# A change to a kernel

A Trainium2 kernel in raw Bass. Each change is traced through the code before it is run; then its result is given, and at the end why.

## The inputs

From the reference program:

~~~python
kernel_name = 'mk_decoder_preln_d2_seqx_r8_0bd736'
~~~

The reference program's inputs, by name, type and shape:

~~~text
x: float32 [16, 256, 128]
ctx_512: float32 [16, 64, 64]
L0_attn_in_proj_w: float32 [512, 128]
L0_attn_conv_w: float32 [256, 1, 4]
L0_attn_conv_b: float32 [256]
L0_attn_x_proj_w: float32 [40, 256]
L0_attn_dt_proj_w: float32 [256, 8]
L0_attn_dt_proj_b: float32 [256]
L0_attn_A_log: float32 [256, 16]
L0_attn_D: float32 [256]
L0_attn_out_proj_w: float32 [128, 256]
L0_attn_gate_w: float32 [8, 128]
L0_attn_w1: float32 [8, 512, 128]
L0_attn_w2: float32 [8, 128, 512]
L0_xattn_Wk: float32 [128, 128]
L0_xattn_bk: float32 [128]
L0_xattn_Wq: float32 [128, 128]
L0_xattn_bq: float32 [128]
L0_xattn_Wv: float32 [128, 128]
L0_xattn_bv: float32 [128]
L0_xattn_Wck: float32 [64, 128]
L0_xattn_bck: float32 [128]
L0_xattn_Wcq: float32 [128, 128]
L0_xattn_bcq: float32 [128]
L0_xattn_Wcv: float32 [64, 128]
L0_xattn_bcv: float32 [128]
L0_xattn_Wp: float32 [128, 128]
L0_xattn_bp: float32 [128]
L0_ffn_clip_x: float32 [1]
L0_ffn_clip_down: float32 [1]
L0_ffn_w_gate: float32 [352, 128]
L0_ffn_w_up: float32 [352, 128]
L0_ffn_w_down: float32 [128, 352]
L1_attn_w_in: float32 [128, 128]
L1_attn_w_out: float32 [128, 128]
L1_attn_w_gate: float32 [128, 128]
L1_attn_b_gate: float32 [128]
L1_attn_log_decay: float32 [64]
L1_attn_frequency: float32 [64]
L1_attn_coupling: float32 [4, 16, 16]
L1_attn_w_mlp1: float32 [512, 128]
L1_attn_b_mlp1: float32 [512]
L1_attn_w_mlp2: float32 [128, 512]
L1_attn_b_mlp2: float32 [128]
L1_attn_ln1_g: float32 [128]
L1_attn_ln1_b: float32 [128]
L1_attn_ln2_g: float32 [128]
L1_attn_ln2_b: float32 [128]
L1_xattn_ln1_g: float32 [128]
L1_xattn_ln1_b: float32 [128]
L1_xattn_ln2_g: float32 [128]
L1_xattn_ln2_b: float32 [128]
L1_xattn_a1_wq: float32 [16, 128, 32]
L1_xattn_a1_wk: float32 [16, 128, 32]
L1_xattn_a1_wv: float32 [16, 128, 32]
L1_xattn_a1_li1_w: float32 [512, 128]
L1_xattn_a1_li1_b: float32 [128]
L1_xattn_a1_lnx_g: float32 [128]
L1_xattn_a1_lnx_b: float32 [128]
L1_xattn_a1_lny_g: float32 [128]
L1_xattn_a1_lny_b: float32 [128]
L1_xattn_a1_ln3_g: float32 [128]
L1_xattn_a1_ln3_b: float32 [128]
L1_xattn_a1_li2_w: float32 [128, 512]
L1_xattn_a1_li2_b: float32 [512]
L1_xattn_a1_li3_w: float32 [512, 128]
L1_xattn_a1_li3_b: float32 [128]
L1_xattn_a2_wq: float32 [16, 128, 32]
L1_xattn_a2_wk: float32 [16, 64, 32]
L1_xattn_a2_wv: float32 [16, 64, 32]
L1_xattn_a2_li1_w: float32 [512, 128]
L1_xattn_a2_li1_b: float32 [128]
L1_xattn_a2_lnx_g: float32 [128]
L1_xattn_a2_lnx_b: float32 [128]
L1_xattn_a2_lny_g: float32 [64]
L1_xattn_a2_lny_b: float32 [64]
L1_xattn_a2_ln3_g: float32 [128]
L1_xattn_a2_ln3_b: float32 [128]
L1_xattn_a2_li2_w: float32 [128, 512]
L1_xattn_a2_li2_b: float32 [512]
L1_xattn_a2_li3_w: float32 [512, 128]
L1_xattn_a2_li3_b: float32 [128]
L1_ffn_Wr: float32 [8, 128]
L1_ffn_W1: float32 [8, 512, 128]
L1_ffn_W2: float32 [8, 128, 256]
~~~

## The kernel

This version passes the check below. Parts that the changes do not touch are left out, as marked.

~~~python
import itertools
import math
from contextlib import ExitStack
import concourse.bass as bass
from concourse import mybir
F32 = mybir.dt.float32
BF16 = mybir.dt.bfloat16
I32 = mybir.dt.int32
U32 = mybir.dt.uint32
ACT = mybir.ActivationFunctionType
ALU = mybir.AluOpType
AX_X = mybir.AxisListType.X
P = 128
NB, L = 16, 256
NT = NB * L // P
TB = L // P
C = 128
# ... lines 18 to 34 left out
        self.eng, self.sem = eng, sem
# ... lines 36 to 76 left out
    def sem(self, name):
        self.sems.append(self.nc.alloc_semaphore(name=self.prefix + name))
        return self.sems[-1]
def load_all(sp, sem, pairs):
    for dst, src in pairs:
        sp.dma_start(dst, src).then_inc(sem, 16)
    return 16 * len(pairs)
class Norm:
# ... lines 85 to 88 left out
        self.power = sc.sb(tag + "power", [P, tiles, 1])
        self.var = sc.sb(tag + "var", [P, tiles, 1])
        self.cell = sc.sb(tag + "cell", [P, 2])
# ... lines 92 to 94 left out
    def setup(self, pool):
        pool.memset(self.power[:], -0.5).then_inc(self.power_ready, 1)
        pool.memset(self.cell[:], 0.0).then_inc(self.power_ready, 1)
        pool.wait_ge(self.power_ready, 2)
    def root(self, nc, pool, turn):
        pool.wait_ge(self.var_ready, turn + 1)
        nc.gpsimd.tensor_tensor(self.rstd[:], self.var[:], self.power[:], ALU.pow).then_inc(self.rstd_ready, 1)
# ... lines 102 to 120 left out
def keep_busy(nc, out, ident, times):
    for i in range(times):
        nc.tensor.matmul(out, ident[:], ident[:], start=True, stop=True)
# ... lines 124 to 151 left out
class Routed:
    def __init__(self, sc, late, ring=NT):
# ... lines 154 to 162 left out
    def send(self, nc, xs, i):
        landed = self.sent if i < NT - self.late else self.late_sent
        for k, row in enumerate((self.first[:, i, :], self.second[:, i % self.ring, :])):
            nc.gpsimd.indirect_dma_start(xs, bass.IndirectOffsetOnAxis(self.idx[:, k, i:i + 1], 0), row, None).then_inc(landed, 16)
class Tiles:
# ... lines 168 to 170 left out
    def __init__(self, nc, sc, ident, dram, tag, glu, store, xres, rt, w, xin, xT, act, y, back, hidP, turnP, yP, final=None):
        self.late = rt.late
        self.early = 24 - rt.late
        self.nc, self.ident, self.dram, self.tag, self.glu, self.xres, self.rt = nc, ident, dram, tag, glu, xres, rt
# ... lines 175 to 181 left out
        self.to = [sc.sb(f"m_to{s}", [P, self.R], U32) for s in range(self.B)]
        self.spill = sc.sb("m_spill", [P, self.B, self.R])
        self.spilled, self.turned, self.xT_ready, self.hidden, self.gated, self.acted, self.summed, self.scaled = (
            sc.sem("m_" + n) for n in ("spilled", "turned", "xT_ready", "hidden", "gated", "acted", "summed", "scaled"))
        self.step, self.added, self.stored = sc.sem("m_step"), sc.sem("m_added"), sc.sem("m_stored")
        self.came = [sc.sem(f"m_came{s}") for s in range(self.B)]
# ... lines 188 to 192 left out
    def load(self, sp, j):
        s = j % self.B
        wait(sp, self.scaled, j - self.B + 1)
        r = sp.value_load(self.rt.map_row[0:1, j:j + 1], min_val=0, max_val=self.E * CAP + self.E * self.W - self.W)
        sp.dma_start(self.xin[s], self.xs[bass.ds(r, self.W), :].rearrange("(p r) c -> p r c", p=P)).then_inc(self.came[s], 16)
        e = sp.value_load(self.rt.map_own[0:1, j:j + 1], min_val=0, max_val=self.E - 1)
        sp.dma_start(self.w[s], self.dram[self.tag + "w"][:, bass.ds(e, 1), :].rearrange("p e n -> p (e n)")
                     ).then_inc(self.came[s], 16)
    def loads(self, sp):
        sp.wait_ge(self.rt.map_ready, 2)
        sp.wait_ge(self.rt.sent, 16 * 2 * (NT - self.late))
        for j in range(self.early):
            self.load(sp, j)
        sp.wait_ge(self.rt.map_ready, 4)
        sp.wait_ge(self.rt.late_sent, 16 * 2 * self.late)
        for j in range(self.early, self.J):
            self.load(sp, j)
# ... lines 210 to 221 left out
    def setup(self, pool):
# ... lines 223 to 230 left out
    def start(self, ve):
        self.st = Steps(ve, self.step)
        ve.wait_ge(self.spilled, 1)
    def turn_in(self, ve, j):
        ve.wait_ge(self.turned, j + 1)
# ... lines 236 to 285 left out
    def turn(self, pe, j):
        pe.wait_ge(self.came[j % self.B], 32 * (j // self.B) + 32)
# ... lines 288 to 290 left out
        ins.then_inc(self.turned, 1)
# ... lines 292 to 311 left out
class TileMap:
# ... lines 313 to 326 left out
    def setup(self, pool):
# ... lines 328 to 333 left out
        ve, st = self.nc.vector, self.st
# ... lines 335 to 339 left out
        ve, st = self.nc.vector, self.st
# ... lines 341 to 351 left out
        st.do(ve.scalar_tensor_tensor(out=place, in0=owner, scalar=float(CAP), in1=place, op0=ALU.mult, op1=ALU.add))
# ... lines 353 to 362 left out
        ve, st = self.nc.vector, self.st
# ... lines 364 to 367 left out
        ve, st = self.nc.vector, self.st
# ... lines 369 to 372 left out
def mamba(nc, xres, rt, ident, dram, mtag, store):
    NS, GN = 16, 4
    NG = NS // GN
    TAPS = 4
    SP = 3 * NG
# ... lines 378 to 384 left out
    with ExitStack() as ctx:
        sc = Scope(nc, ctx, "s1_")
        win = sc.sb("win", [P, 512])
        conv = sc.sb("conv", [P, TAPS, 256])
        wtap = sc.sb("wtap", [P, TAPS, 256])
# ... lines 390 to 404 left out
        cell = sc.sb("cell", [P, 2])
# ... lines 406 to 410 left out
        xnT = sc.sb("xnT", [P, TAPS - 1 + L])
# ... lines 412 to 436 left out
        before = sc.sb("before", [P, P])
# ... lines 438 to 441 left out
        which = sc.sb("which", [P, 2, T, 1])
# ... lines 443 to 451 left out
        bcP = [sc.ps(f"bcP{s}", [P, GN, L]) for s in range(2)]
# ... lines 453 to 465 left out
        mx = Tiles(nc, sc, ident, dram, mtag, False, store, xres, rt,
                   w=[wide0[:, 8 * P * s:8 * P * (s + 1)] for s in range(B)],
                   xin=[spare0[:, D * s:D * (s + 1)].rearrange("p (r c) -> p r c", r=R) for s in range(B)],
                   xT=[spare0[:, D * B + XW * s:D * B + XW * (s + 1)] for s in range(2)],
                   act=[spare1[:, HID * s:HID * (s + 1)].rearrange("p (k n) -> p k n", k=4) for s in range(2)],
                   y=[spare1[:, 2 * HID + OUT * s:2 * HID + OUT * (s + 1)].rearrange("p (r c) -> p r c", r=R) for s in range(B)],
# ... lines 472 to 478 stand in the diff
                 "out_ready", "oss_ready", "orr_ready", "x2_ready", "kept", "means", "shifts", "grown", "kept_part", "taps", "skips",
                 "consts", "rturned", "rowT_ready", "logits", "lgs_ready", "doubled", "chosen", "split", "shared", "ranked", "slotted",
                 "run_ready", "counted", "route_step")
        S = {n: sc.sem(n) for n in names}
# ... lines 483 to 495 left out
        def batches(eng):
            for j in turns(eng, NB // 2, last=7):
                for s in range(2):
# ... lines 499 to 513 stand in the diff
            mx.loads(sp)
            sp.wait_ge(S["summed"], 2 * NB)
            mx.close(sp)
        @block.gpsimd
        def _(pool):
            pool.memset(xnT[:, 0:TAPS - 1], 0.0).then_inc(S["zeroed"], 1)
            for c in range(2):
                pool.memset(decay[c][:, :, 0:1], 0.0).then_inc(S["zeroed"], 1)
            norm.setup(pool)
            st = Steps(pool, S["pool_step"])
            st.begin(0)
            st.do(nc.gpsimd.memset(cell[:], 0.0))
            spare = cell[0:1, :]
            def front(t):
                pool.wait_ge(S["means"], 2 if isinstance(t, int) and t == 0 else 4)
                wait(pool, S["xn_ready"], t)
                nc.gpsimd.tensor_tensor(norm.rstd[:], rows(var, t), norm.power[:], ALU.pow).then_inc(norm.rstd_ready, 1)
# ... lines 531 to 535 left out
                st.done(nc.gpsimd.tensor_tensor(rr[:], ss[:], norm.power[:, :, 0], ALU.pow))
                st.hold(spare)
                nc.gpsimd.tensor_scalar(rr[:], rr[:], 1e12 * math.sqrt(C), None, ALU.min).then_inc(S["rr_ready"], 1)
# ... lines 539 to 555 left out
            def grow(t):
                pool.wait_ge(S["h_ready"], t + 1)
# ... lines 558 to 566 left out
            def root_out(t):
                pool.wait_ge(S["oss_ready"], t + 1)
                wait(pool, S["x2_ready"], t)
                st.done(nc.gpsimd.tensor_tensor(orr[:], oss[:], norm.power[:, :, 0], ALU.pow))
# ... lines 571 to 580 left out
            tmap.setup(pool)
            mx.setup(pool)
# ... lines 583 to 621 left out
        def _(ac):
            def norm_in(t):
# ... lines 624 to 628 left out
                ins.then_inc(S["h_ready"], 1)
            def unit(t, s):
                ac.wait_ge(S["rr_ready"], t + 1)
                ac.wait_ge(S["h_ready"], t + 1)
                wait(ac, S["turned"], t - 1)
# ... lines 634 to 636 left out
                ins.then_inc(S["xn_ready"], 1)
# ... lines 638 to 666 left out
            def turn_in(t):
                ac.wait_ge(S["turned"], t + 1)
                wait(ac, S["projected"], 2 * t)
                nc.scalar.activation(xnT[:, TAPS - 1:], turnP, ACT.Copy).then_inc(S["xnT_ready"], 1)
# ... lines 671 to 708 left out
            def decays(t, c, lo, hi):
                if c == 0:
                    ac.wait_ge(S["delta_ready"], t + 1)
                    if isinstance(t, int) and t == 0:
                        ac.wait_ge(S["setup"], 2)
                        ac.wait_ge(S["zeroed"], 3)
# ... lines 715 to 723 left out
            for q in range(2):
                here = slice(32 * q, 32 * q + 32)
                nc.scalar.activation(sel[here], ident[here, here].unsqueeze(2).to_broadcast([32, 32, P]), ACT.Copy
                                     ).then_inc(S["selected"], 1)
            ac.wait_ge(S["weights"], LOADED)
            front(0, 0)
            nc.scalar.activation(aneg[:], alog[:], ACT.Exp).then_inc(S["setup"], 1)
# ... lines 731 to 766 left out
            for j in range(2, J):
                mx.tile_on_scalar(ac, j)
            mx.fetch(ac)
# ... lines 770 to 775 stand in the diff
                if k == 0:
                    pe.wait_ge(S["bc3_ready"], t + 1)
                line = GN * k if k < 2 * NG else GN * (k - NG)
                for n in range(GN):
                    ins = nc.tensor.matmul(bcP[k % 2][:, n, :], sel[:, line + n, :], bc3[s][:], start=True, stop=True)
                ins.then_inc(S["bc_ready"], 1)
            def front_in(t, s):
                pe.wait_ge(S["xn_ready"], t + 1)
                wait(pe, S["sres_ready"], t)
                for g in range(TB):
                    ins = nc.tensor.transpose(turnP[:, g * P:(g + 1) * P], xn[s][:, g, :], ident[:])
# ... lines 787 to 793 stand in the diff
                    for k in range(TAPS):
                        ins = nc.tensor.matmul(xmP[:, c, :], wtap[:, k, c * P:(c + 1) * P], xnT[:, k:k + L],
                                               start=(k == 0), stop=(k == TAPS - 1))
                ins.then_inc(S["projected"], 1)
                wait(pe, S["sres_ready"], t)
                for c in range(2):
                    ins = nc.tensor.matmul(resP[:, c, :], win[:, 256 + c * P:256 + (c + 1) * P], xnT[:, TAPS - 1:],
# ... lines 801 to 806 stand in the diff
                        ins = nc.tensor.matmul(dblP[0:m, j, :], w[:, c, :], u[s][:, c, :], start=(c == 0), stop=(c == 1))
                ins.then_inc(S["dbl_ready"], 1)
                pe.wait_ge(S["dt_copied"], t + 1)
# ... lines 810 to 864 left out
            pe.wait_ge(S["selected"], 3)
# ... lines 866 to 933 left out
        def _(ve):
            st = Steps(ve, S["step"])
            st.begin(0)
            ve.wait_ge(norm.power_ready, 2)
            def stats(lo, hi):
                st.hold(norm.cell)
                for i in range(lo, hi):
                    st.done(nc.vector.bn_stats(stat[:, i, 0:6], xres[:, i, :]))
                st.hold(norm.cell)
                for i in range(lo, hi):
                    st.done(nc.vector.bn_aggr(stat[:, i, 6:8], stat[:, i, 0:6]))
# ... lines 945 to 958 stand in the diff
            nc.vector.tensor_scalar(aneg[:], aneg[:], -1.0, None, ALU.mult).then_inc(S["setup"], 1)
            def inputs(t, s, g):
                r = t * SP + g
# ... lines 962 to 964 left out
                for c in range(2):
                    ins = nc.vector.tensor_tensor(state[s][:, c, GN * g:GN * g + GN, :], bcP[g % 2][:],
# ... lines 967 to 978 left out
            def outputs(t, s, c, g):
# ... lines 980 to 984 left out
                nc.vector.tensor_tensor(part, part, bcP[k % 2][:], ALU.mult).then_inc(S["bc_used"], 1)
# ... lines 986 to 1060 left out
def mlp(nc, xres, ident, dram, tag, src, dst):
# ... lines 1062 to 1065 left out
    with ExitStack() as ctx:
        sc = Scope(nc, ctx, tag)
# ... lines 1068 to 1080 left out
        names = ("front_loaded", "loaded", "step", "tail_step", "xn_ready", "turned", "xT_ready", "hidden", "acted", "out", "out_used")
        S = {n: sc.sem(n) for n in names}
# ... lines 1083 to 1097 left out
        def _(sp):
            load_all(sp, S["front_loaded"], [(ln[:], dram[tag + "ln"]), (w1[:], dram[tag + "w1"])])
            load_all(sp, S["loaded"], [(b1[:], dram[tag + "b1"]), (w2[:], dram[tag + "w2"]),
                                       (b2[:], dram[tag + "b2"].to_broadcast([P, C]))])
        @block.gpsimd
        def _(pool):
            norm.setup(pool)
# ... lines 1105 to 1107 left out
        def _(ac):
            def turn_in(t, s):
                ac.wait_ge(S["turned"], t + 1)
# ... lines 1111 to 1115 left out
            ac.wait_ge(S["loaded"], 48)
# ... lines 1117 to 1124 left out
        def _(pe):
            pe.wait_ge(S["front_loaded"], 32)
            def turn(t, s):
                pe.wait_ge(S["xn_ready"], t + 1)
# ... lines 1129 to 1131 left out
                ins.then_inc(S["turned"], 1)
# ... lines 1133 to 1146 left out
            pe.wait_ge(S["loaded"], 48)
# ... lines 1148 to 1155 left out
        def _(ve):
            st = Steps(ve, S["step"])
            def front(t, s):
                wait(ve, S["turned"], t - 1)
                norm.rows(nc, ve, st, t, lambda g: row(src, t, g), lambda g: xn[s][:, g, :])
                st.sync()
                nc.vector.tensor_copy(seen[:], xn[s][:, 0, 0:1]).then_inc(S["xn_ready"], 1)
# ... lines 1163 to 1173 left out
            ve.wait_ge(S["loaded"], 48)
# ... lines 1175 to 1184 left out
def mlp_route(nc, xres, ident, dram, tag, mtag, src, rt, store, back, final):
# ... lines 1186 to 1196 left out
    with ExitStack() as ctx:
        sc = Scope(nc, ctx, tag)
# ... lines 1199 to 1213 left out
        before = sc.sb("before", [P, P])
# ... lines 1215 to 1221 left out
        which = sc.sb("which", [P, 2, G, 1])
# ... lines 1223 to 1234 left out
        names = ("front_loaded", "loaded", "consts", "step", "xn_ready", "turned", "xT_ready", "hidden", "acted", "out", "out_used",
                 "normed", "rturned", "rowT_ready", "doubled", "logits", "chosen", "split", "shared", "ranked", "slotted", "run_ready", "counted")
        S = {n: sc.sem(n) for n in names}
# ... lines 1238 to 1248 left out
        st = Steps(nc.vector, S["step"])
# ... lines 1250 to 1256 left out
        def _(sp):
            load_all(sp, S["front_loaded"], [(ln[:], dram[tag + "ln"]), (w1[:], dram[tag + "w1"])])
            load_all(sp, S["loaded"], [(b1[:], dram[tag + "b1"]), (w2[:], dram[tag + "w2"]),
                                       (b2[:], dram[tag + "b2"].to_broadcast([P, C])), (wr[:], dram[mtag + "wr"])])
            mx.loads(sp)
            mx.close(sp)
        @block.gpsimd
        def _(pool):
            norm.setup(pool)
            rnorm.setup(pool)
# ... lines 1267 to 1270 left out
            for k, row in enumerate((first, second)):
                pool.iota(row[:, :, C], pattern=[[1, NT]], base=CAP * k, channel_multiplier=NT, **exact).then_inc(S["consts"], 1)
            tmap.setup(pool)
            mx.setup(pool)
# ... lines 1275 to 1298 left out
        def _(ac):
            def turn_in(t):
                ac.wait_ge(S["turned"], t + 1)
# ... lines 1302 to 1306 left out
            ac.wait_ge(S["loaded"], 64)
# ... lines 1308 to 1332 left out
        def _(pe):
            pe.wait_ge(S["front_loaded"], 32)
            def turn(t):
                pe.wait_ge(S["xn_ready"], t + 1)
# ... lines 1337 to 1339 left out
                ins.then_inc(S["turned"], 1)
# ... lines 1341 to 1374 left out
            pe.wait_ge(S["loaded"], 64)
# ... lines 1376 to 1405 left out
        def _(ve):
# ... lines 1407 to 1409 left out
            def front(t):
                norm.scaled(nc, ve, st, t, lambda g: tile(src, t, g), lambda g: xn[t % 2][:, g, :])
                st.sync()
                nc.vector.tensor_copy(seen[:], xn[t % 2][:, 0, 0:1]).then_inc(S["xn_ready"], 1)
# ... lines 1414 to 1449 left out
            ve.wait_ge(S["loaded"], 64)
            ve.wait_ge(S["consts"], 8)
            carry(0)
            for t in range(N + 4):
# ... lines 1454 to 1468 left out
                if t + 2 < N:
                    ve.wait_ge(S["turned"], t + 1)
# ... lines 1471 to 1488 left out
class Prepare:
    def __init__(self, nc, sc, src, hat, dst, affine, twice, add_to):
        self.nc, self.src, self.hat, self.dst, self.affine, self.twice, self.add_to = nc, src, hat, dst, affine, twice, add_to
# ... lines 1492 to 1499 left out
        self.gain = sc.sb("gain", [P, 2, C])
        self.consts = sc.sem("n_consts")
        self.means = [sc.sem(f"n_means{k}") for k in range(2)]
# ... lines 1503 to 1511 stand in the diff
        return buf[:, TB * b:TB * b + TB, :]
    def setup(self, pool):
# ... lines 1514 to 1516 left out
    def stats(self, ve, st, b, k):
        nc = self.nc
        src = self.dst if self.affine and k == 1 else self.src
        wait(ve, self.factors[k], b)
        if self.affine and k == 1:
# ... lines 1522 to 1528 left out
    def roots(self, pool, st, b, k, free):
# ... lines 1530 to 1535 left out
        if self.twice and k == 0:
            st.do(nc.gpsimd.tensor_tensor(self.ra[:], self.vb[:], self.half[:], ALU.pow))
# ... lines 1538 to 1540 left out
            st.do(nc.gpsimd.tensor_tensor(self.rb[:], self.vb[:], self.half[:], ALU.pow))
            st.do(nc.gpsimd.tensor_tensor(scale[:], self.ra[:], self.rb[:], ALU.mult))
        else:
            st.do(nc.gpsimd.tensor_tensor(scale[:], self.vb[:], self.half[:], ALU.pow))
# ... lines 1545 to 1547 left out
    def scaled(self, ac, b, k, out, done):
        nc = self.nc
        src = self.dst if self.affine and k == 1 else self.src
# ... lines 1551 to 1556 left out
        self.scaled(ac, b, 0, lambda g: self.row(self.dst, b, g), self.formed)
    def affinely(self, pool, st, b):
        nc = self.nc
# ... lines 1560 to 1565 stand in the diff
            pool.wait_ge(self.affined, b + 1)
            st.do(nc.gpsimd.tensor_tensor(self.rows(self.add_to, b), self.rows(self.add_to, b), mine, ALU.add))
def attend_self(nc, ident, dram, tag, hat, base, dst, kind, D, ln, bias, src, affine=None, twice=False):
# ... lines 1569 to 1579 left out
    with ExitStack() as ctx:
        sc = Scope(nc, ctx, tag)
# ... lines 1582 to 1596 left out
        cell = sc.sb("cell", [P, 2])
# ... lines 1598 to 1614 left out
        names = ["loaded", "values_spread", "values_out", "bo_ready", "biased", "masks", "zeroed", "bias_ready", "ident16_ready", "step", "pool_step", "staged", "scores",
                 "maxed", "exped", "turned", "probT_ready", "pv", "o_out", "recip", "expanded", "carried"]
# ... lines 1617 to 1619 left out
        S = {n: sc.sem(n) for n in names}
        made = {n: sc.sem("made_" + n) for n in items}
        used = {n: sc.sem("used_" + n) for n in items}
        prep = Prepare(nc, sc, src, hat, base if affine else None, affine, twice, None)
# ... lines 1624 to 1653 left out
        loads = [(wq[:], dram[tag + "wq"]), (wk[:], dram[tag + "wk"]), (wv[:], dram[tag + "wv"]), (wo[:], dram[tag + "wo"]),
                 (bo[:], dram[tag + "bo"].to_broadcast([P, C]))]
        if bias:
# ... lines 1657 to 1666 stand in the diff
            if kind == "causal":
                pool.memset(mask16[:], 0.0).then_inc(S["masks"], 1)
                pool.wait_ge(S["masks"], 1)
# ... lines 1670 to 1677 left out
            if not WIDE:
                for s in range(2):
                    pool.memset(v[s][:], 0.0).then_inc(S["zeroed"], 1)
            st = Steps(pool, S["pool_step"])
            st.begin(0)
            st.done(nc.gpsimd.memset(cell[:], 0.0))
            prep.setup(pool)
            def stage_in(t, s):
                wait(pool, used["T"], t - 1)
# ... lines 1687 to 1692 stand in the diff
                                        ).then_inc(S["carried"], 1)
            def last_norm(t, s):
                prep.roots(pool, st, t, 1, S["staged"] if affine else prep.hat_ready)
                if not affine:
                    stage_in(t, s)
                carry(t)
            def first_norm(t):
                prep.roots(pool, st, t, 0, prep.formed)
                prep.affinely(pool, st, t)
            def expand(t):
# ... lines 1703 to 1707 left out
                                          ).then_inc(S["expanded"], 1)
                else:
                    for r in range(TB):
# ... lines 1711 to 1717 stand in the diff
            if affine:
                first_norm(1)
            for t, s in batches(pool):
# ... lines 1721 to 1725 left out
                if affine and t + 2 < NB:
# ... lines 1727 to 1729 left out
        def _(ac):
            def last_norm(t, s):
                if affine:
                    prep.scaled(ac, t, 1, lambda g: hs[s][:, g, :], S["staged"])
                else:
                    prep.scaled(ac, t, 1, lambda g: prep.row(hat, t, g), prep.hat_ready)
            if affine:
                prep.first(ac, 0)
            last_norm(0, 0)
            ac.wait_ge(S["loaded"], LOADED)
# ... lines 1740 to 1747 left out
            if not WIDE:
                ac.wait_ge(S["zeroed"], 2)
# ... lines 1750 to 1787 left out
            def exps(t, s, p):
                i = p % 2
                n = t * PAIRS + p
                wait(ac, S["turned"], n - 1)
# ... lines 1792 to 1794 left out
                for r, (a, b) in enumerate(CUTS):
# ... lines 1796 to 1810 left out
            if affine:
                prep.first(ac, 1)
            for t, s in batches(ac):
                for p in range(PAIRS):
# ... lines 1815 to 1822 left out
                    if p == 5 and affine and t + 2 < NB:
                        prep.first(ac, t + 2)
# ... lines 1825 to 1827 left out
        def _(pe):
            pe.wait_ge(S["loaded"], LOADED)
# ... lines 1830 to 1832 left out
            def make(n, b, s):
# ... lines 1834 to 1858 left out
                elif n in ("R0", "R1"):
                    pe.wait_ge(S["expanded"], b + 1)
                    for i, c in enumerate((2 * int(n[1]), 2 * int(n[1]) + 1) if WIDE else (0,)):
# ... lines 1862 to 1868 left out
            def scores(t, s, p):
# ... lines 1870 to 1879 left out
                if kind == "causal":
# ... lines 1881 to 1883 left out
                    for r, (a, b) in enumerate(CUTS):
# ... lines 1885 to 1887 left out
                else:
                    for r, (a, b) in enumerate(CUTS):
# ... lines 1890 to 1893 left out
            def turn(t, s, p):
# ... lines 1895 to 1897 left out
                for h in range(2):
                    for m, a in enumerate(BLOCKS):
                        ins = nc.tensor.transpose(probP[:, h, m * P:m * P + P], prob[i][:, h, a:a + P], ident[:])
                ins.then_inc(S["turned"], 1)
# ... lines 1902 to 1949 left out
        def _(ve):
            st = Steps(ve, S["step"])
# ... lines 1952 to 1954 left out
            def maxes(t, s, p):
# ... lines 1956 to 1959 left out
                if kind == "causal":
                    for r, (a, b) in enumerate(CUTS):
# ... lines 1962 to 1966 left out
            def turn_out(t, s, p):
                i = p % 4
                ve.wait_ge(S["turned"], t * PAIRS + p + 1)
# ... lines 1970 to 1994 left out
            if affine:
                prep.stats(ve, st, 0, 0)
            prep.stats(ve, st, 0, 1)
            if affine:
                prep.stats(ve, st, 1, 0)
            ve.wait_ge(S["loaded"], LOADED)
# ... lines 2001 to 2004 left out
            for t, s in batches(ve):
                st.begin(t)
                for p in range(PAIRS):
# ... lines 2008 to 2015 left out
                    if p == 0 and not last(t):
                        prep.stats(ve, st, t + 1, 1)
                    if p == 3 and affine and t + 2 < NB:
                        prep.stats(ve, st, t + 2, 0)
# ... lines 2020 to 2024 left out
def attend_cross(nc, ident, dram, tag, hat, base, dst, D, ln, bias, ctx_ln, affine=None, add_to=None):
# ... lines 2026 to 2034 left out
    with ExitStack() as ctx:
        sc = Scope(nc, ctx, tag)
# ... lines 2037 to 2048 left out
        cell = sc.sb("cell", [P, 2])
# ... lines 2050 to 2073 left out
        names = ["loaded", "biased", "sel_ready", "zeroed", "bias_ready", "cstep", "step", "pool_step", "staged", "scores", "maxed",
                 "subbed", "exped", "turned", "probT_ready", "pv", "densed", "o_out", "recip", "expanded", "yT_mm", "yT_ready",
# ... lines 2076 to 2079 left out
        S = {n: sc.sem(n) for n in names}
        made = {n: sc.sem("made_" + n) for n in items}
        used = {n: sc.sem("used_" + n) for n in items}
        prep = Prepare(nc, sc, base, hat, base, affine, False, add_to) if affine else None
# ... lines 2084 to 2104 left out
        loads = [(wq[:], dram[tag + "wq"]), (wk[:], dram[tag + "wk"]), (wv[:], dram[tag + "wv"]), (wo[:], dram[tag + "wo"]),
                 (craw[:], dram["ctx"])]
        if bias:
            loads += [(bq[:], dram[tag + "bq"]), (bk[:], dram[tag + "bk"])]
        else:
            loads += [(bo[:], dram[tag + "bo"].to_broadcast([P, C]))]
        if ln:
# ... lines 2112 to 2122 stand in the diff
            for s in range(2):
                pool.memset(v[s][:], 0.0).then_inc(S["zeroed"], 1)
            pool.memset(sel[:], 1.0).then_inc(S["sel_ready"], 1)
# ... lines 2126 to 2134 left out
            st.done(nc.gpsimd.memset(cell[:], 0.0))
            cnorm.setup(pool)
            if affine:
                prep.setup(pool)
            if ctx_ln:
                cnorm.root(nc, pool, 0)
            def first_norm(t):
                prep.roots(pool, st, t, 0, prep.formed)
                prep.affinely(pool, st, t)
                nc.gpsimd.tensor_tensor(rows(dst, t), rows(base, t), bo[:].unsqueeze(1).to_broadcast([P, TB, C]), ALU.add
                                        ).then_inc(S["carried"], 1)
            if affine:
                pool.wait_ge(S["loaded"], LOADED)
                first_norm(0)
                prep.roots(pool, st, 0, 1, S["staged"])
                first_norm(1)
                prep.roots(pool, st, 1, 1, S["staged"])
            pool.wait_ge(S["yT_ready"], 2)
            def stage_in(t, s):
                if not affine:
# ... lines 2155 to 2186 left out
            if affine:
                first_norm(2)
            for t, s in batches(pool):
# ... lines 2190 to 2193 left out
                if affine and more:
                    prep.roots(pool, st, t + 2, 1, S["staged"])
# ... lines 2196 to 2199 left out
                if affine and t + 3 < NB:
# ... lines 2201 to 2203 left out
        def _(ac):
            def last_norm(t):
                prep.scaled(ac, t, 1, lambda g: hs[t % 2][:, g, :], S["staged"])
            if affine:
                for t in range(2):
                    prep.first(ac, t)
                    last_norm(t)
            ac.wait_ge(S["loaded"], LOADED)
# ... lines 2212 to 2214 left out
            ac.wait_ge(S["zeroed"], 2)
            for i, half in enumerate((itemA, itemB)):
# ... lines 2217 to 2253 left out
            def exps(t, s, u):
                i = u % 2
                n = t * U + u
                wait(ac, S["turned"], n - 1)
# ... lines 2258 to 2260 left out
            def turn_out(t, s, u):
                i = u % 2
                ac.wait_ge(S["turned"], t * U + u + 1)
# ... lines 2264 to 2276 left out
            if affine:
                prep.first(ac, 2)
            for t, s in batches(ac):
                for u in range(U):
# ... lines 2281 to 2288 left out
                    if affine and u == 1 and t + 2 < NB:
                        last_norm(t + 2)
                    if affine and u == 3 and t + 3 < NB:
                        prep.first(ac, t + 3)
# ... lines 2293 to 2296 left out
        def _(pe):
            pe.wait_ge(S["loaded"], LOADED)
            if ctx_ln:
                pe.wait_ge(S["chat_ready"], 1)
            for i, half in enumerate((itemA, itemB)):
# ... lines 2302 to 2305 left out
            def make(n, b, s):
# ... lines 2307 to 2316 left out
                elif n in ("Q0", "Q1"):
                    for i, c in enumerate((2 * int(n[1]), 2 * int(n[1]) + 1) if WIDE else (0,)):
# ... lines 2319 to 2326 left out
                elif n in ("R0", "R1"):
                    pe.wait_ge(S["expanded"], b + 1)
                    P_ = itemA if n == "R0" else itemB
                    for i, c in enumerate((2 * int(n[1]), 2 * int(n[1]) + 1) if WIDE else (0,)):
# ... lines 2331 to 2349 left out
            def turn(t, s, u):
# ... lines 2351 to 2356 left out
                ins.then_inc(S["turned"], 1)
# ... lines 2358 to 2390 left out
        def _(ve):
            st = Steps(ve, S["step"])
            st.begin(0)
            if ctx_ln:
                ve.wait_ge(S["loaded"], LOADED)
# ... lines 2396 to 2424 left out
            def take(n, b, s):
# ... lines 2426 to 2428 left out
                if n == "L":
                    if affine:
                        ve.wait_ge(S["carried"], b + 1)
                    nc.vector.tensor_tensor(rows(dst, b), rows(dst if affine else base, b), itemA[:, 0:TB * P].rearrange("p (g c) -> p g c", g=TB),
# ... lines 2433 to 2441 left out
            if affine:
                for b in range(2):
                    prep.stats(ve, st, b, 0)
                    prep.stats(ve, st, b, 1)
                prep.stats(ve, st, 2, 0)
            for t, s in batches(ve):
                st.begin(t)
                for u in range(U):
# ... lines 2450 to 2456 left out
                    if affine and u == 0 and t + 2 < NB:
                        prep.stats(ve, st, t + 2, 1)
                    if affine and u == 2 and t + 3 < NB:
                        prep.stats(ve, st, t + 3, 0)
# ... lines 2461 to 2491 left out
class Waves:
    def __init__(self, nc, sc):
# ... lines 2494 to 2496 left out
        self.power = sc.sb("power", [K, K])
# ... lines 2498 to 2508 left out
        self.zeroed = sc.sem("zeroed")
# ... lines 2510 to 2516 left out
def stage3(nc, xres, ident, dram, w):
    I = 352
# ... lines 2519 to 2522 left out
    Q = 8
# ... lines 2524 to 2532 left out
    with ExitStack() as ctx:
        sc = Scope(nc, ctx, "s3_")
# ... lines 2535 to 2552 left out
        power = sc.sb("power", [P, Q])
        rstd = sc.sb("rstd", [P, NT])
        shift = sc.sb("shift", [P, NT])
        cell = sc.sb("cell", [P, 2])
# ... lines 2557 to 2576 left out
        names = ("loaded", "filled", "flat", "step", "w_q", "w_turned", "wT", "sig_ready", "xmax_ready", "xall_ready",
                 "xq_ready", "turned", "xqT_ready", "diag_ready", "wdrow_turned", "wdrow_ready", "gate", "up", "silu_ready",
                 "hid_ready", "hmax_ready", "hall_ready", "hq_ready", "out", "out_used", "id16", "flattened", "means", "rstd_ready", "shifts", "xn_ready", "quant", "y_ready", "x_ready")
        S = {n: sc.sem(n) for n in names}
# ... lines 2581 to 2587 left out
        def _(sp):
            sp.wait_ge(S["filled"], 2)
            cut = lambda w: w[0:2 * P, :].rearrange("(c p) h -> p c h", p=P)
            load_all(sp, S["loaded"],
# ... lines 2592 to 2595 left out
            load_all(sp, w.wave_loaded, [(w.ld[:], dram["s4_ld"]), (w.fr[:], dram["s4_fr"])])
# ... lines 2597 to 2605 left out
        def _(pool):
            pool.memset(wgu[:, :, 2, :], 1.0).then_inc(S["filled"], 1)
            pool.memset(ones[:], 1.0).then_inc(S["filled"], 1)
            pool.memset(cell[:], 0.0).then_inc(S["flattened"], 1)
            pool.memset(power[:], -0.5).then_inc(S["flattened"], 1)
            pool.memset(hmaxs[:], 0.0).then_inc(S["flattened"], 1)
            pool.iota(w.power[:], pattern=[[1, K]], base=0, channel_multiplier=0,
                      allow_small_or_imprecise_dtypes=True).then_inc(w.powers, 1)
            pool.memset(w.table[:], 0.0).then_inc(w.zeroed, 1)
            pool.wait_ge(S["flattened"], 3)
            for q in range(NQ):
                mine = slice(q * Q, q * Q + Q)
                pool.wait_ge(S["means"], 2 * q + 2)
                nc.gpsimd.tensor_tensor(rstd[:, mine], var[:, mine], power[:], ALU.pow).then_inc(S["rstd_ready"], 1)
# ... lines 2620 to 2625 left out
            for part in range(4):
                here = slice(16 * part, 16 * part + 16)
                nc.gpsimd.tensor_tensor(w.magp[:, here], w.magn[:].to_broadcast([K, 16]), w.power[:, here], ALU.pow
# ... lines 2629 to 2634 stand in the diff
            for q in range(NQ):
                ac.wait_ge(S["shifts"], q + 1)
                for i in range(q * Q, q * Q + Q):
                    ins = nc.scalar.activation(xn[:, i, :], xres[:, i, :], ACT.Identity, bias=shift[:, i:i + 1],
                                               scale=rstd[:, i:i + 1])
                ins.then_inc(S["xn_ready"], 1)
            ac.wait_ge(S["loaded"], 16 * LOADS)
# ... lines 2642 to 2653 left out
            def turn_in(t):
                ac.wait_ge(S["turned"], t + 1)
                nc.scalar.activation(cols(xqT[:], t), turnP[t % 2][:, 0:W], ACT.Copy).then_inc(S["xqT_ready"], 1)
            turn_in(0)
            for t in range(N):
                if t + 1 < N:
                    turn_in(t + 1)
                for c, m in enumerate(MC):
# ... lines 2662 to 2667 left out
            for t in range(N):
                ac.wait_ge(S["quant"], t + 1)
                wait(ac, S["out"], t - 1)
                for c, m in enumerate(MC):
# ... lines 2672 to 2674 left out
        def _(pe):
# ... lines 2676 to 2681 left out
            for c, m in enumerate(MC):
# ... lines 2683 to 2687 left out
            def turn(t):
# ... lines 2689 to 2692 left out
                ins.then_inc(S["turned"], 1)
            turn(0)
            pe.wait_ge(S["wdrow_ready"], 1)
            for t in range(N):
# ... lines 2697 to 2699 left out
                for c, m in enumerate(MC):
# ... lines 2701 to 2706 left out
            for t in range(N):
# ... lines 2708 to 2710 left out
                for g in range(G):
                    for c, m in enumerate(MC):
# ... lines 2713 to 2716 left out
        def _(ve):
            st = Steps(ve, S["step"])
            st.begin(0)
            ve.wait_ge(S["flattened"], 3)
            for q in range(NQ):
                mine = slice(q * Q, q * Q + Q)
                st.hold(cell)
                for i in range(q * Q, q * Q + Q):
                    st.done(nc.vector.bn_stats(stat[:, i, 0:6], xres[:, i, :]))
                st.hold(cell)
# ... lines 2727 to 2731 left out
            ve.wait_ge(S["loaded"], 16 * LOADS)
# ... lines 2733 to 2751 left out
            def angles():
                ve.wait_ge(w.powers, 1)
                ve.wait_ge(w.wave_loaded, 32)
                st.do(nc.vector.tensor_scalar(w.phase[:], w.power[:], w.fr[:, 0:1], None, ALU.mult))
# ... lines 2756 to 2764 left out
            def tables():
                ve.wait_ge(w.trig_ready, 1)
                ve.wait_ge(w.magp_ready, 4)
                ve.wait_ge(w.zeroed, 1)
# ... lines 2769 to 2775 left out
            for q in range(NQ):
                ve.wait_ge(S["xn_ready"], q + 1)
# ... lines 2778 to 2794 left out
            def sizes(t):
                ve.wait_ge(S["hid_ready"], t * NC + NC)
                for c, m in enumerate(MC):
                    st.done(nc.vector.tensor_reduce(hmaxs[0:m, t * NC + c:t * NC + c + 1], cols(hid[0:m, c, :], t), AX_X, ALU.max,
                                                    apply_absolute_value=True))
            for t in range(N):
                for c, m in enumerate(MC):
# ... lines 2802 to 2816 left out
            def quant(t):
                for c, m in enumerate(MC):
# ... lines 2819 to 2821 left out
                for c, m in enumerate(MC):
# ... lines 2823 to 2847 left out
def stage4(nc, xres, ident, dram, waves):
# ... lines 2849 to 2857 left out
    with ExitStack() as ctx:
        sc = Scope(nc, ctx, "s4_")
# ... lines 2860 to 2874 left out
        cell = sc.sb("cell", [P, 2])
# ... lines 2876 to 2901 left out
        names = ("ln_loaded", "front_loaded", "loaded", "blocks", "zeroed", "consts", "ones_ready",
                 "hand_ready", "weff_mm",
                 "weff_ready", "step", "back_step", "pool_step", "var_ready", "rs_ready", "xn_ready", "turned", "xT_ready",
                 "beta_mm", "beta_ready", "gate_mm", "gate_ready", "states", "states_out", "staged", "cturned", "cT_ready", "h_mm",
                 "x1_ready", "var2_ready", "rstd2_ready", "n2_ready", "n2_turned", "x2T_ready", "hidden", "acted", "out", "out_used")
        S = {n: sc.sem(n) for n in names}
# ... lines 2908 to 2913 left out
        def _(sp):
            load_all(sp, S["ln_loaded"], [(ln[:], dram["s4_ln"])])
            load_all(sp, S["front_loaded"], [(win[:].rearrange("p a k -> p (a k)"), dram["s4_win"]), (wg[:], dram["s4_wg"]),
                                             (bg[:], dram["s4_bg"])])
            load_all(sp, S["loaded"], [(wout[:], dram["s4_wout"]), (w1[:], dram["s4_w1"]), (b1[:], dram["s4_b1"]),
                                       (w2[:], dram["s4_w2"]), (b2[:], dram["s4_b2"].to_broadcast([P, C]))])
            sp.wait_ge(S["zeroed"], 1)
# ... lines 2921 to 2923 left out
        def _(pool):
# ... lines 2925 to 2928 left out
            pool.memset(cell[:], 0.0).then_inc(S["consts"], 1)
            pool.memset(cpl[:], 0.0).then_inc(S["zeroed"], 1)
            pool.memset(ones[:], 1.0).then_inc(S["ones_ready"], 1)
            pool.wait_ge(S["consts"], 3)
            def roots(t):
                s = t % 2
                pool.wait_ge(S["var_ready"], t + 1)
                wait(pool, S["xn_ready"], t - 1)
                st.do(nc.gpsimd.tensor_tensor(ra[s][:], var[s][:], half[:], ALU.pow))
# ... lines 2938 to 2957 left out
            for t in range(N):
# ... lines 2959 to 2961 left out
                nc.gpsimd.tensor_tensor(ra[0][:], var[0][:], half[:], ALU.pow).then_inc(S["rstd2_ready"], 1)
        @block.scalar
        def _(ac):
            ac.wait_ge(S["ln_loaded"], 16)
            def turn_in(t):
                ac.wait_ge(S["turned"], t + 1)
# ... lines 2968 to 2999 left out
            ac.wait_ge(S["loaded"], 80)
# ... lines 3001 to 3011 left out
        def _(pe):
            keep_busy(nc, moreP[:, 0:P], ident, 40)
            pe.wait_ge(S["front_loaded"], 48)
            pe.wait_ge(S["ones_ready"], 1)
            def turn(t):
                pe.wait_ge(S["xn_ready"], t + 1)
# ... lines 3018 to 3020 left out
                ins.then_inc(S["turned"], 1)
# ... lines 3022 to 3040 left out
            pe.wait_ge(S["loaded"], 80)
# ... lines 3042 to 3112 left out
        def _(ve):
            st = Steps(ve, S["step"])
# ... lines 3115 to 3117 left out
            def stats(step, s, src, done):
                step.hold(cell)
                for g in range(G):
                    step.done(nc.vector.bn_stats(stat[s][:, g, 0:6], src(g)))
                step.hold(cell)
                for g in range(G):
                    step.done(nc.vector.bn_aggr(stat[s][:, g, 6:8], stat[s][:, g, 0:6]))
                step.sync()
                nc.vector.tensor_scalar(var[s][:], stat[s][:, :, 7], EPS, None, ALU.add).then_inc(done, 1)
            def scaled(t):
                s = t % 2
                ve.wait_ge(S["rs_ready"], t + 1)
                wait(ve, S["turned"], t - 1)
# ... lines 3131 to 3134 left out
                nc.vector.tensor_copy(seen[:], xn[s][:, 0, 0:1]).then_inc(S["xn_ready"], 1)
# ... lines 3136 to 3148 left out
            ve.wait_ge(S["loaded"], 80)
            ve.wait_ge(S["gate_ready"], N)
            ve.wait_ge(S["turned"], N)
# ... lines 3152 to 3213 left out
def stage5(nc, xres, ident, dram, rt):
    with ExitStack() as ctx:
        sc = Scope(nc, ctx, "s5_")
# ... lines 3217 to 3219 left out
        attend_self(nc, ident, dram, "s5a_", hat, x, xo, "after", 32, True, False, xres,
                    affine=(dram["s5ln1_g"], dram["s5ln1_b"]), twice=True)
        mlp(nc, xres, ident, dram, "s5m_", xo, x)
        attend_cross(nc, ident, dram, "s5c_", hat, x, xo, 32, True, False, True,
                     affine=(dram["s5ln2_g"], dram["s5ln2_b"]), add_to=xres)
# ... lines 3225 to 3245 left out
def build(nc, dram, out):
    with ExitStack() as ctx:
        sc = Scope(nc, ctx, "")
        xres = sc.sb("xres", [P, NT, C])
        ident = sc.sb("ident", [P, P])
        came = sc.sem("came")
# ... lines 3252 to 3254 left out
        filled = sc.sem("filled")
        xs = [nc.dram_tensor(f"sorted{k}", (BLANKS * P * HOLES, C + 2), F32).ap() for k in range(2)]
        acc = nc.dram_tensor("parts", (2 * NB * L + SPILL, C), F32).ap()
# ... lines 3258 to 3268 stand in the diff
                pool.wait_ge(blanked, 1)
                pool.memset(blank[:, :, C:C + 1], 1e6).then_inc(blanked, 1)
                identity(nc, pool, ident[:], ready)
# ... lines 3272 to 3279 left out
    arrays, dram = {}, {}
# ... lines 3281 to 3283 left out
        dram[name] = nc.dram_tensor("in_" + name, a.shape, mybir.dt.from_np(a.dtype), kind="ExternalInput").ap()
# ... lines 3285 to 3288 left out
~~~

## The check

Each version is built for the chip and then run in the instruction-level simulator with its race detector on. The run must end, and the outputs must be finite and agree with the reference within bounds. A version can fail by a data race, a semaphore race, a deadlock, NaN or inf, wrong values, a read of memory that it has not written, or a refusal by the build. The simulator fills memory that was never written with NaN and refuses most reads of bytes that still belong to an earlier tile.

## Change 1, to the kernel above

~~~diff
--- before.py
+++ after.py
@@ -472,7 +472,7 @@
                    back=[wide1[:, NT * C * k:NT * C * (k + 1)].rearrange("p (n c) -> p n c", n=NT) for k in range(2)],
                    hidP=[bcP[s][:] for s in range(2)], turnP=xmP[:, 0, :], yP=[resP[:, 0, :], ysumP[:, 0, :]])
         tallyP = xmP[:, 0, 0:E]
-        names = ("weights", "zeroed", "selected", "setup", "step", "h_ready", "xn_ready", "rr_ready", "turned",
+        names = ("weights", "taps_loaded", "x_loaded", "zeroed", "selected", "setup", "step", "h_ready", "xn_ready", "rr_ready", "turned",
                  "xnT_ready", "projected", "u_ready", "sres_ready", "dbl_ready", "dt_copied", "bc_copied",
                  "high_ready", "bc3_ready", "pool_step", "pre_ready", "mag_ready", "em_ready", "lg_ready", "pos_ready",
                  "delta_ready", "du_ready", "decayed", "bc_ready", "bc_used", "scanned", "summed", "yT_ready",
@@ -499,15 +499,17 @@
                     yield 2 * j + s, s, not (isinstance(j, int) and j == NB // 2 - 1 and s == 1)
         def routed(t):
             return (t - 6) // 4 if isinstance(t, int) and t in (6, 10, 14) else None
-        LOADED = 16 * 14
+        LOADED = 16 * 9
         @block.sync
         def _(sp):
             pairs = [(conv[:, k, :], dram["s1_conv"][k:k + 1, :].to_broadcast([P, 256])) for k in range(TAPS)]
             pairs += [(win[:], dram["s1_win"]), (convb[:], dram["s1_convb"]), (xp_bc[:], dram["s1_xp_bc"]),
                       (xp_dt[:], dram["s1_xp_dt"]), (dtw[:], dram["s1_dt"]), (dtb[:], dram["s1_dtb"]),
                       (alog[:], dram["s1_alog"]), (dskip[:], dram["s1_d"]), (wout[:], dram["s1_out"]), (wr[:], dram[mtag + "wr"])]
-            assert load_all(sp, S["weights"], pairs) == LOADED
-            sp.wait_ge(S["weights"], LOADED)
+            load_all(sp, S["taps_loaded"], pairs[:TAPS + 1])
+            assert load_all(sp, S["weights"], pairs[TAPS + 1:]) == LOADED
+            sp.dma_start(xres[:, TB:, :], dram["x"].rearrange("(t p) c -> p t c", p=P)[:, TB:, :]).then_inc(S["x_loaded"], 16)
+            sp.wait_ge(S["x_loaded"], 16)
             fill_blanks(sp, *dram["blank"])
             sp.wait_ge(S["summed"], 2 * NB - 2)
             sp.wait_ge(S["scanned"], 2 * NB - 1)
@@ -770,6 +772,7 @@
         @block.tensor
         def _(pe):
             pe.wait_ge(S["zeroed"], 3)
+            keep_busy(nc, bcP[0][:, 0, 0:P], ident, 12)
             def spread(t, s, k):
                 r = t * SP + k
                 wait(pe, S["bc_used"], r - 1)
@@ -787,7 +790,6 @@
                 ins.then_inc(S["turned"], 1)
                 pe.wait_ge(S["xnT_ready"], t + 1)
                 if isinstance(t, int) and t == 0:
-                    pe.wait_ge(S["weights"], LOADED)
                     pe.wait_ge(S["taps"], 1)
                 wait(pe, S["delta_ready"], t)
                 for c in range(2):
@@ -801,6 +803,8 @@
                                            start=True, stop=True)
                 ins.then_inc(S["projected"], 1)
             def front_out(t, s):
+                if t == 0:
+                    pe.wait_ge(S["weights"], LOADED)
                 pe.wait_ge(S["u_ready"], t + 1)
                 for w, m, j in ((xp_dt, 8, 1), (xp_bc, 32, 0)):
                     for c in range(2):
@@ -945,14 +949,17 @@
                 st.sync()
                 nc.vector.tensor_scalar(var[:, lo:hi], stat[:, lo:hi, 7:8], EPS, None, ALU.add).then_inc(S["means"], 1)
                 nc.vector.tensor_scalar(nmean[:, lo:hi], stat[:, lo:hi, 6], -1.0, None, ALU.mult).then_inc(S["means"], 1)
+            ve.wait_ge(dram["came"], 16)
             stats(0, TB)
-            ve.wait_ge(S["weights"], LOADED)
+            ve.wait_ge(S["taps_loaded"], 16 * (TAPS + 1))
             for k in range(TAPS):
                 ins = nc.vector.tensor_tensor(wtap[:, k, :], win[:, 0:256], conv[:, k, :], ALU.mult)
             ins.then_inc(S["taps"], 1)
+            ve.wait_ge(S["weights"], LOADED)
             for c in range(2):
                 ins = nc.vector.tensor_scalar(dd[:, c, :], ident[:], dskip[:, c:c + 1], None, ALU.mult)
             ins.then_inc(S["skips"], 1)
+            ve.wait_ge(S["x_loaded"], 16)
             stats(TB, NT)
             nc.vector.tensor_copy(sel[64:96], ident[64:96, 64:96].unsqueeze(2).to_broadcast([32, 32, P])).then_inc(S["selected"], 1)
             ve.wait_ge(S["setup"], 1)
@@ -1503,9 +1510,10 @@
         self.factors = [sc.sem(f"n_factors{k}") for k in range(2)]
         self.formed = sc.sem("formed")
         self.affined = sc.sem("affined")
+        self.gained = sc.sem("gained")
         self.hat_ready = sc.sem("hat_ready")
-    def loads(self):
-        return [(self.gain[:, i, :], a.to_broadcast([P, C])) for i, a in enumerate(self.affine or ())]
+    def load(self, sp):
+        load_all(sp, self.gained, [(self.gain[:, i, :], a.to_broadcast([P, C])) for i, a in enumerate(self.affine or ())])
     def row(self, buf, b, g):
         return buf[:, b * TB + g, :]
     def rows(self, buf, b):
@@ -1560,6 +1568,8 @@
         wide = lambda i: self.gain[:, i, :].unsqueeze(1).to_broadcast([P, TB, C])
         mine = self.rows(self.dst, b)
         pool.wait_ge(self.formed, b + 1)
+        if b == 0:
+            pool.wait_ge(self.gained, 32)
         st.do(nc.gpsimd.tensor_tensor(mine, mine, wide(0), ALU.mult))
         nc.gpsimd.tensor_tensor(mine, mine, wide(1), ALU.add).then_inc(self.affined, 1)
         if self.add_to is not None:
@@ -1657,10 +1667,10 @@
             loads += [(bq[:], dram[tag + "bq"]), (bk[:], dram[tag + "bk"]), (bv[:], dram[tag + "bv"])]
         if ln:
             loads += [(lnw[:], dram[tag + "ln"])]
-        loads += prep.loads()
         LOADED = 16 * len(loads)
         @block.sync
         def _(sp):
+            prep.load(sp)
             load_all(sp, S["loaded"], loads)
         @block.gpsimd
         def _(pool):
@@ -1687,6 +1697,8 @@
                 pool.wait_ge(prep.hat_ready, t + 1)
                 nc.gpsimd.tensor_copy(hs[s][:], rows(hat, t)).then_inc(S["staged"], 1)
             def carry(t):
+                if t == 0:
+                    pool.wait_ge(S["loaded"], LOADED)
                 if bias:
                     pool.wait_ge(S["bo_ready"], 1)
                 nc.gpsimd.tensor_tensor(rows(dst, t), rows(base, t), bo[:].unsqueeze(1).to_broadcast([P, TB, C]), ALU.add
@@ -1711,7 +1723,6 @@
                         ins = nc.gpsimd.tensor_copy(rdx[:, r, :].rearrange("p (j c d) -> p j c d", j=4, c=4),
                                                     rden[:, r, :].rearrange("p (c j) -> p j c", c=4).unsqueeze(3).to_broadcast([P, 4, 4, D]))
                     ins.then_inc(S["expanded"], 1)
-            pool.wait_ge(S["loaded"], LOADED)
             if affine:
                 first_norm(0)
             last_norm(0, 0)
@@ -2112,11 +2123,11 @@
             loads += [(lnw[:], dram[tag + "ln"])]
         if ctx_ln:
             loads += [(cln[:], dram[tag + "cln"])]
-        if affine:
-            loads += prep.loads()
         LOADED = 16 * len(loads)
         @block.sync
         def _(sp):
+            if affine:
+                prep.load(sp)
             load_all(sp, S["loaded"], loads)
         @block.gpsimd
         def _(pool):
@@ -2629,6 +2640,9 @@
                                         ).then_inc(w.magp_ready, 1)
             pool.wait_ge(S["hmax_ready"], 1)
             nc.gpsimd.partition_all_reduce(hall[:], hmax[:], P, bass.bass_isa.ReduceOp.max).then_inc(S["hall_ready"], 1)
+            nc.gpsimd.tensor_tensor(cell[:, 0:1], power[:, 0:1], power[:, 0:1], ALU.mult).then_inc(S["flattened"], 1)
+            pool.wait_ge(S["flattened"], 4)
+            nc.gpsimd.tensor_tensor(cell[:, 1:2], cell[:, 0:1], power[:, 0:1], ALU.pow).then_inc(S["flattened"], 1)
         @block.scalar
         def _(ac):
             nc.scalar.activation(ident16[:], ident[:], ACT.Copy).then_inc(S["id16"], 1)
@@ -3258,11 +3272,11 @@
         dram["m1_store"], dram["m6_store"] = (xs[0], acc, filled), (xs[1], acc, filled)
         dram["blank"] = (xs, blank, blanked, filled)
         dram["out"] = out
+        dram["came"] = came
         with nc.Block() as block:
             @block.sync
             def _(sp):
-                sp.dma_start(xres[:], dram["x"].rearrange("(t p) c -> p t c", p=P)).then_inc(came, 16)
-                sp.wait_ge(came, 16)
+                sp.dma_start(xres[:, 0:TB, :], dram["x"].rearrange("(t p) c -> p t c", p=P)[:, 0:TB, :]).then_inc(came, 16)
             @block.gpsimd
             def _(pool):
                 pool.memset(blank[:], 0.0).then_inc(blanked, 1)
~~~

### Trace

1. The diff, in order.
   - mamba names: new semaphores `taps_loaded` and `x_loaded`.
   - mamba sync: `LOADED` goes from 16*14 to 16*9; five loads move to `taps_loaded`; `xres[:, TB:, :]` is loaded here on `x_loaded`; the wait before `fill_blanks` changes.
   - mamba tensor: `keep_busy` writes `bcP[0][:, 0, 0:P]` 12 times; the `weights` wait moves from the projection to `front_out`.
   - mamba vector: waits on `came`, `taps_loaded`, `weights` and `x_loaded`.
   - Prepare: semaphore `gained`, method `load`, a wait of 32 in `affinely`.
   - attend_self: gains leave `loads`; the pool wait on `loaded` moves into `carry`. attend_cross: gains leave `loads`.
   - stage3 pool: a mult and a pow on `cell`, with two `flattened` increments.
   - build: loads only `xres[:, 0:TB, :]`, and sync no longer waits for it.

2. Load counts. `pairs` holds 4 conv rows, then win, convb, xp_bc, xp_dt, dtw, dtb, alog, dskip, wout, wr: 14. `pairs[:TAPS + 1]` is conv and win, 5 loads or 80; the rest is 9 loads or 144. The assert compares 144 with 16*9. Every wait on either semaphore is for the full total, which satisfies the Trainium skill's warning that partial DMA counts prove nothing.

3. Can tile data be read before it lands? TB is 256/128 = 2 and NT is 32, so the early DMA covers tiles 0 and 1 and the late one tiles 2 to 31. Vector runs `ve.wait_ge(dram["came"], 16)` before `stats(0, TB)`, and `ve.wait_ge(S["x_loaded"], 16)` before `stats(TB, NT)`. The DMA ranges are disjoint.

4. Other readers of `xres`. `front(0)` on pool waits for `means` 2, later batches for 4. Vector issues two `means` increments per `stats` call, so 4 needs both increments of `stats(TB, NT)`. Pool then increments `norm.rstd_ready`. The Scalar body of `norm_in` is left out; its visible consumers run through `h_ready` and `xn_ready`. Batch 1 uses tiles 2 and 3, whose root waits for 4, and batch 15 likewise. Data that needs the root is therefore behind the proper load.

5. Can removing sync's wait on `came` lose the semaphore or race with a clear? `came` belongs to the outer scope and is carried in `dram["came"]`; its only printed increment is 16 and the vector wait asks for 16. The wait exists on the first user, so this holds.

6. PE before its weights. The projection multiplies `wtap` and later reads `win[:, 256 + ...]`. `pe.wait_ge(S["taps"], 1)` remains; vector increments `taps` on the last of four products, issued after `taps_loaded` reaches 80. That covers both `wtap` and `win`. `front_out` reads `xp_dt` and `xp_bc` after the new `weights` wait at t = 0; later `dtw` and `wout` reads follow on PE.

7. Is `if t == 0` in `front_out` safe when t is a loop value? Other lines guard with `isinstance(t, int)`. For integer 0 the wait is emitted. For a loop value a false answer omits a wait already passed, and a true one adds a wait that stays satisfied at 144. Whether comparing such a value could refuse is not shown by printed lines, and `turns` is left out. Some uncertainty stays here.

8. Does the warm-up damage PSUM? `bcP[0]` is [P, 4, 256] fp32, 4 KiB; the target is its first 512 bytes, inside one bank. `ident` was made in the earlier block, and Scalar also reads it for `sel` with no local wait printed. Later `spread` matmuls on the same PE overwrite with `start=True`, and vector reads after `bc_ready`. The Trainium skill states matmuls start and complete in program order, so no reader sees warm-up values.

9. Deadlock in mamba. Sync issues all loads without waiting on compute, then waits for `x_loaded`. Vector's `taps` needs only DMA. Scalar waits for `weights` before `front(0, 0)`; pool's batch-0 root needs `means` 2, given before vector's DMA waits. No cycle appears. `fill_blanks` still receives `blanked`, so its source keeps its own signal.

10. Prepare gains. `load` issues two DMAs when affine, 32 on `gained`; `affinely(0)` waits for 32 before `wide(0)`. Batch 1 and later run on the same pool afterwards. With `affine` None the list is empty and `affinely` is not called. In attend_cross `prep` is None unless affine, and the call is guarded.

11. attend_self pool. Before the moved wait, pool runs `first_norm(0)` and the roots; the printed operands, `vb`, `half`, `dst` and `gain` among them, are not from `loads`. `bo` is read in `carry`, where t = 0 waits for `LOADED`. `last_norm(0, 0)` reaches `carry(0)` in both affine forms, before any later `carry`. The later pool work formerly covered by the wait follows that call. Scalar, PE and vector keep theirs. LOADED is computed from the shortened list.

12. stage3 tail. `flattened` reaches 3 by memsets; pool itself waits for 3 early, so the fourth increment cannot help vector's wait for 3. The mult writes `cell[:, 0:1]` = 0.25, pool waits for 4, and the pow writes 0.25^-0.5 = 2, finite. Operands are SBUF fp32, legal on GPSIMD. Does it race with vector's `st.hold(cell)`? The printed holds are in the first statistics loop; pool reaches the new lines after `hmax_ready`, which needs hidden sizes much later on vector. Between them stands at least the `means`, `rstd_ready`, `shifts` and `xn_ready` chain. The body of `hold` is left out, but no later printed hold meets the writes.

13. Weighing. No certain fault emerged. The riskiest new access is vector's read of `xres` whose DMA now outlives its block, closed by `ve.wait_ge(dram["came"], 16)` and `ve.wait_ge(S["x_loaded"], 16)`. Residual doubt sits in the unguarded `t == 0` and in omitted lines. The forecast is a pass.

Verdict before the run: it passes the check (chance of passing: 77 in 100).

### Result

The version passed the check. It also gave the right result on a Trainium2 chip.

## Why change 1 passed

A near version failed with a semaphore race:

~~~text
SemaphoreRace: SP (I-93) increments semaphore 100:came from 16 to 32 and is not ordered after DVE (I-7361)'s wait for it >= 16, which can be met by SP (I-52) (incremented it to 16) and also by this update: on hardware the wait may pass after either.
~~~

From that version to this one:

~~~diff
--- before.py
+++ after.py
@@ -473,5 +473,5 @@
                    hidP=[bcP[s][:] for s in range(2)], turnP=xmP[:, 0, :], yP=[resP[:, 0, :], ysumP[:, 0, :]])
         tallyP = xmP[:, 0, 0:E]
-        names = ("weights", "taps_loaded", "zeroed", "selected", "setup", "step", "h_ready", "xn_ready", "rr_ready", "turned",
+        names = ("weights", "taps_loaded", "x_loaded", "zeroed", "selected", "setup", "step", "h_ready", "xn_ready", "rr_ready", "turned",
                  "xnT_ready", "projected", "u_ready", "sres_ready", "dbl_ready", "dt_copied", "bc_copied",
                  "high_ready", "bc3_ready", "pool_step", "pre_ready", "mag_ready", "em_ready", "lg_ready", "pos_ready",
@@ -509,6 +509,6 @@
             load_all(sp, S["taps_loaded"], pairs[:TAPS + 1])
             assert load_all(sp, S["weights"], pairs[TAPS + 1:]) == LOADED
-            sp.dma_start(xres[:, TB:, :], dram["x"].rearrange("(t p) c -> p t c", p=P)[:, TB:, :]).then_inc(dram["came"], 16)
-            sp.wait_ge(dram["came"], 32)
+            sp.dma_start(xres[:, TB:, :], dram["x"].rearrange("(t p) c -> p t c", p=P)[:, TB:, :]).then_inc(S["x_loaded"], 16)
+            sp.wait_ge(S["x_loaded"], 16)
             fill_blanks(sp, *dram["blank"])
             sp.wait_ge(S["summed"], 2 * NB - 2)
@@ -960,5 +960,5 @@
                 ins = nc.vector.tensor_scalar(dd[:, c, :], ident[:], dskip[:, c:c + 1], None, ALU.mult)
             ins.then_inc(S["skips"], 1)
-            ve.wait_ge(dram["came"], 32)
+            ve.wait_ge(S["x_loaded"], 16)
             stats(TB, NT)
             nc.vector.tensor_copy(sel[64:96], ident[64:96, 64:96].unsqueeze(2).to_broadcast([32, 32, P])).then_inc(S["selected"], 1)
~~~

The place that could most easily break is the split load of `xres`. Sync in `build` now starts the load of tiles 0 and 1 with `.then_inc(came, 16)` and goes on without waiting, so that DMA can still be in flight when sync in `mamba` issues the load of `xres[:, TB:, :]`. Each load has its own semaphore: vector waits `ve.wait_ge(dram["came"], 16)` before `stats(0, TB)` and `ve.wait_ge(S["x_loaded"], 16)` before `stats(TB, NT)`.

The near version put both loads on `came`. SP (I-93) then took it from 16 to 32 with nothing ordering it after DVE (I-7361)'s wait for >= 16, nor after the increment by SP (I-52) which that wait counts. The message states the rule that decides: that wait can be met by SP (I-52) and also by I-93. The three differing hunks name `x_loaded`, attach the late DMA to it, and point sync's and vector's second waits at it.

The Trainium skill's DMA page gives the hardware ground: a DMA's 16 increments come from engines that finish independently, so two DMAs in flight on one semaphore can fill the count before the first has landed. In the original kernel one DMA and `sp.wait_ge(came, 16)` in the same block protected this. The near version on a chip: not run.

The trace in hindsight. Steps 3 and 5 decided it: step 5 found that the only printed increment of `came` is 16, which is exactly what the near version lacked. Step 9 has false words: "given before vector's DMA waits". `ve.wait_ge(dram["came"], 16)` stands before `stats(0, TB)`, so `means` 2 follows that wait and precedes only the waits on `taps_loaded`, `weights` and `x_loaded`. Its words "Vector's `taps` needs only DMA" are also too wide: vector first passes `ve.wait_ge(norm.power_ready, 2)`, which pool's memsets in `norm.setup` raise. The no-cycle finding survives, since `came` needs only a DMA and no wait is printed ahead of those memsets on pool. The result settles step 7's doubt about `if t == 0` only for this kernel, where every `t` from `batches` is an integer: the build accepted it, and comparing a loop value stays untested. Steps 4, 11 and 12 rested partly on left-out lines, namely `norm_in`, later pool work and `hold`; the pass shows no fault there in this run.

To carry over. When one load is split in two and the wait between the parts is dropped, check that a part waited for on its own has its own semaphore, because a wait for the first part's count can be met by the second part's increments.
